# A change to a kernel

A Trainium2 kernel in raw Bass. Each change is traced through the code before it is run; then its result is given, and at the end why.

## The inputs

From the reference program:

~~~python
kernel_name = 'mk_flamingo_gated_d2_seqx_r4_119c44'
~~~

The reference program's inputs, by name, type and shape:

~~~text
x: float32 [4, 512, 256]
ctx_1024: float32 [4, 1601, 256]
g_xattn: float32 [2]
g_ffn: float32 [2]
L0_xattn_Wq_c: float32 [256, 256]
L0_xattn_bq_c: float32 [256]
L0_xattn_Wk_s: float32 [256, 256]
L0_xattn_bk_s: float32 [256]
L0_xattn_Wv_s: float32 [256, 256]
L0_xattn_bv_s: float32 [256]
L0_xattn_Wq_s: float32 [256, 256]
L0_xattn_bq_s: float32 [256]
L0_xattn_Wk_c: float32 [256, 256]
L0_xattn_bk_c: float32 [256]
L0_xattn_Wv_c: float32 [256, 256]
L0_xattn_bv_c: float32 [256]
L0_xattn_Wg: float32 [256, 512]
L0_xattn_bg: float32 [256]
L0_ffn_router_w: float32 [256, 8]
L0_ffn_up_w: float32 [8, 256, 1024]
L0_ffn_down_w: float32 [8, 1024, 256]
L1_xattn_Wq: float32 [256, 256]
L1_xattn_bq: float32 [256]
L1_xattn_Wk: float32 [256, 256]
L1_xattn_bk: float32 [256]
L1_xattn_Wv: float32 [256, 256]
L1_xattn_bv: float32 [256]
L1_xattn_Wo: float32 [256, 256]
L1_xattn_bo: float32 [256]
L1_ffn_gate_w: float32 [256, 8]
L1_ffn_gate_b: float32 [8]
L1_ffn_w1: float32 [8, 256, 1024]
L1_ffn_b1: float32 [8, 1024]
L1_ffn_w2: float32 [8, 1024, 256]
L1_ffn_b2: float32 [8, 256]
~~~

## The kernel

This version passes the check below. Parts that the changes do not touch are left out, as marked.

~~~python
from contextlib import ExitStack
import numpy as np
import concourse.bass as bass
from concourse import mybir
F32 = mybir.dt.float32
F16 = mybir.dt.float16
I32 = mybir.dt.int32
F32R = mybir.dt.float32r
ALU = mybir.AluOpType
ACT = mybir.ActivationFunctionType
AX = mybir.AxisListType
P = 128
BATCH, TOK, D = 4, 512, 256
CTX = 1601
KD = D // P
TT = TOK // P
NT = BATCH * TT
CHUNKS = 4
CW = 2 * -(-CTX // (2 * CHUNKS))
CTXP = CHUNKS * CW
CLAST = CTX - (CHUNKS - 1) * CW
CT = -(-CTX // P)
CREM = CTX - (CT - 1) * P
E, H = 8, 1024
HT = H // P
TOP = (4, 2)
EPS = 1e-5
SCALE = 1.0 / float(np.sqrt(np.float32(D)))
BLOCK = 256
BT = BLOCK // P
NB = BATCH * TOK // BLOCK
M = NB * BT
SPARE = BATCH * TOK
ROWS = SPARE + BLOCK
ROW = D + E
STAGE = 1024
NSTAGE = 3
_COLS = [
# ... lines 39 to 43 left out
COL = {}
# ... lines 45 to 48 left out
NCOL = _at
PAIRED = COL["bk_s"][0], COL["router1"][1]
def f32(ap):
    return ap.bitcast(F32)
class Queue:
    def __init__(self, sem):
        self.sem, self.steps, self.count = sem, [], 0
    def do(self, step, after=()):
        need = {}
        for sem, value in after:
            if value > need.get(sem.name, (None, 0))[1]:
                need[sem.name] = (sem, value)
        self.steps.append((step, list(need.values())))
        self.count += 1
        return (self.sem, self.count)
    def plain(self, step):
        self.steps.append(("plain", step))
    def only_if(self, register, above):
        self.steps.append(("if", register, above, self.count))
    def end_ifs(self):
        self.steps.append(("end", self.count))
    def last(self):
        return (self.sem, self.count)
    def emit(self, engine):
        self.at, self.registers = 0, {}
        self._emit(engine, {}, 0)
    def _emit(self, engine, passed, depth):
        while self.at < len(self.steps):
# ... lines 77 to 82 left out
            elif entry[0] == "if":
                _, register, above, count = entry
                with engine.If(self.registers[register] > above):
                    self._emit(engine, dict(passed), depth + 1)
                end = self.steps[self.at][1]
                if end > count:
                    with engine.Else():
                        if count:
                            engine.wait_ge(self.sem, count)
                        engine.nop().then_inc(self.sem, end - count)
                if depth:
                    return
                self.at += 1
            else:
                step, need = entry
                for sem, value in need:
                    if passed.get(sem.name, 0) < value:
                        engine.wait_ge(sem, value)
                        passed[sem.name] = value
                step(engine).then_inc(self.sem, 1)
class Loads:
    def __init__(self):
        self.steps, self.total = [], {}
    def do(self, dst, src, sem, after=()):
        self.total[sem.name] = self.total.get(sem.name, 0) + 16
        self.steps.append((dst, src, sem, list(after)))
        return (sem, self.total[sem.name])
    def emit(self, engine):
        passed = {}
        for dst, src, sem, after in self.steps:
            for s, value in after:
                if passed.get(s.name, 0) < value:
                    engine.wait_ge(s, value)
                    passed[s.name] = value
            engine.dma_start(dst, src).then_inc(sem, 16)
class Buf:
    def __init__(self, *aps):
        self.aps = aps
        self.ready, self.free = [], []
    @property
    def hi(self):
        return self.aps[0]
    @property
    def lo(self):
        return self.aps[1]
    @property
    def ap(self):
        return self.aps[0]
class Ring:
    def __init__(self, bufs):
        self.bufs, self.n = bufs, 0
    def take(self):
        b = self.bufs[self.n % len(self.bufs)]
        self.n += 1
        return b
def build(nc, t, out):
    ctx = ExitStack()
    with ctx:
        def sem(name):
            return ctx.enter_context(nc.semaphore(name))
        pe, act, dve, pool = (Queue(sem(f"{n}_steps")) for n in ("pe", "act", "dve", "pool"))
        loads = Loads()
        engines = (pe, act, dve, pool)
        def sb(name, shape, dtype=F32, stack=ctx):
            return stack.enter_context(nc.sbuf_tensor(name, shape, dtype))
        def pair(name, shape, stack=ctx):
            hi, lo = sb(name + "_hi", shape, F32R, stack), sb(name + "_lo", shape, F32R, stack)
            whole = tuple(slice(None) for _ in shape)
            return Buf(hi[whole], lo[whole])
        ps = ctx.enter_context(nc.psum_tensor("banks", [P, 8, 512], F32))
        small = sb("small", [P, NCOL])
# ... lines 154 to 161 left out
        before, ones, places, tiles_m = (half[:, i * P:i * P + n] for i, n in enumerate((P, P, P, M)))
        xn = Buf(sb("xn", [P, TT, ROW])[:, :, :])
        turned = pair("turned", [P, KD, TOK])
        chosen = sb("chosen", [P, NT, E], F16)
        earlier = sb("earlier", [P, NT + 1, E], F16)
        lists = sb("lists", [P, E * M])
        shared = [sb(f"onehot{i}", [P, E * P], F16) for i in range(2)]
        onehot = Ring([Buf(s[:, :].rearrange("p (e q) -> p e q", e=E)) for s in shared])
        pairwise = shared[0][:, :].bitcast(F32)
        above, same = (pairwise[:, i * TT * E * E:(i + 1) * TT * E * E].rearrange("p (t a b) -> p t a b", t=TT, a=E)
# ... lines 172 to 185 left out
            def __init__(self, name):
                self.stats = sb(name + "_stats", [P, TT, 6])
                self.moments = sb(name + "_moments", [P, TT, 2])
                self.rstd = sb(name + "_rstd", [P, TT])
                self.free = []
# ... lines 191 to 195 left out
        s_acc = [sem(f"residual_out{i}") for i in range(2)]
        slots = Ring([Buf(stage[:, i, :]) for i in range(NSTAGE)])
        for i, s in enumerate(slots.bufs):
            s.sem = sem(f"stage{i}_in")
        def col(name, i=None, n=1):
            a, b = COL[name]
            return small[:, a:b] if i is None else small[:, a + i:a + i + n]
        ident = col("ident")
        t_small = loads.do(small[:, :], t["small"], s_small)
        t_half = loads.do(half[:, :], t["half"], s_half)
        t_b2 = loads.do(b2[:, :], t["b2"], s_b2)
        rows_d = [nc.dram_tensor(f"rows{i}", (ROWS, ROW), F32, kind="Internal").ap() for i in range(2)]
        acc_d = [nc.dram_tensor("residual0", (ROWS, D), F32, kind="Internal").ap(), out]
        t_zero = dve.do(lambda e: e.memset(xn.ap, 0.0))
        for i in range(2):
            for d, w, q in ((rows_d[i], ROW, s_rows[i]), (acc_d[i], D, s_acc[i])):
                z = loads.do(d[SPARE:ROWS, :].rearrange("(t p) d -> p t d", p=P), xn.ap[:, 0:BT, 0:w], q, [t_zero])
                xn.free.append(z)
        t_mh = pool.do(lambda e: e.memset(minus_half[:, :], -0.5))
        t_tanh = act.do(lambda e: e.activation(tanh_g[:, :], col("gates"), ACT.Tanh), [t_small])
        t_bg = dve.do(lambda e: e.tensor_scalar(half_bg[:, :], col("bg"), 0.5, None, ALU.mult), [t_small])
        t_bo = dve.do(lambda e: e.tensor_scalar(bo_g[:, :], col("bo"), tanh_g[:, 1:2], None, ALU.mult), [t_tanh])
        t_sp = dve.do(lambda e: e.tensor_copy(small_p.hi, small[:, PAIRED[0]:PAIRED[1]]), [t_small])
        t_sp = dve.do(lambda e: e.tensor_tensor(small_p.lo, small[:, PAIRED[0]:PAIRED[1]], f32(small_p.hi),
                                                ALU.subtract), [t_sp])
        small_p.ready = [t_sp]
        def pcol(name, i, n):
            a = COL[name][0] - PAIRED[0] + i
            return small_p.hi[:, a:a + n], small_p.lo[:, a:a + n]
        def bring(src, n, hi, lo, after):
            slot = slots.take()
            landed = loads.do(slot.ap[:, :n], src, slot.sem, slot.free)
            view = slot.ap[:, :n]
            if len(hi.shape) == 3:
                view = view.rearrange("p (a b) -> p a b", a=hi.shape[1])
            made = dve.do(lambda e: e.tensor_copy(hi, view), [landed, *after])
            made = pool.do(lambda e: e.tensor_tensor(lo, view, f32(hi), ALU.subtract), [made, *after])
            slot.free = [made]
            return made
        def three(e, dst, lhs, rhs, first, last):
            for n, (a, b) in enumerate(((lhs[0], rhs[0]), (lhs[0], rhs[1]), (lhs[1], rhs[0]))):
                mm = e.matmul(dst, a, b, start=first and n == 0, stop=last and n == 2, skip_group_check=True)
            return mm
        def split(src, hi, lo, after, bias=None):
            if bias is None:
                a = act.do(lambda e: e.activation(hi, src, ACT.Copy), after)
                return dve.do(lambda e: e.tensor_tensor(lo, src, f32(hi), ALU.subtract), [a, *after])
            a = act.do(lambda e: e.activation(hi, src, ACT.Identity, bias=bias), after)
            return dve.do(lambda e: e.scalar_tensor_tensor(lo, src, bias, f32(hi), ALU.add, ALU.subtract), [a, *after])
        def norm_stats(nb, x, ready):
            for i in range(TT):
                v = dve.do(lambda e, i=i: e.bn_stats(nb.stats[:, i, :], x.ap[:, i, :]), [*ready, *nb.free])
                v = dve.do(lambda e, i=i: e.bn_aggr(nb.moments[:, i, :], nb.stats[:, i, :]), [v])
            v = dve.do(lambda e: e.tensor_scalar(nb.rstd[:, :], nb.moments[:, :, 1], EPS, None, ALU.add), [v])
            v = pool.do(lambda e: e.tensor_tensor(nb.rstd[:, :], nb.rstd[:, :], minus_half[:, :], ALU.pow), [v, t_mh])
            for i in range(TT):
                v1 = dve.do(lambda e, i=i: e.tensor_scalar(xn.ap[:, i, 0:D], x.ap[:, i, :], nb.moments[:, i, 0:1],
                                                           nb.rstd[:, i:i + 1], ALU.subtract, ALU.mult), [v, *xn.free])
            xn.ready, xn.free, nb.free = [v1], [], [v1]
        def norm_turn(dst, banks):
            made = []
            for k in range(KD):
                bank = banks.take()
                def turn(e, k=k, bank=bank):
                    for i in range(TT):
                        mm = e.transpose(bank.ap[:, i * P:(i + 1) * P], xn.ap[:, i, k * P:(k + 1) * P], ident)
                    return mm
                m = pe.do(turn, [*xn.ready, *bank.free])
                bank.free = [split(bank.ap, dst.hi[:, k, :], dst.lo[:, k, :], [m, *dst.free])]
                made += bank.free
            xn.free = [m]
            dst.ready, dst.free = made, []
        def barrier():
            return [q.last() for q in engines]
        def attention(layer, start, x_d, x_there):
            st = ExitStack()
            two_way = layer == 0
            n = f"a{layer}_"
            gate_col = tanh_g[:, 2 * 0 + layer:2 * 0 + layer + 1]
            weights = pair(n + "weights", [P, t[f"aw{layer}"].shape[1]], st)
            ctx_c = pair(n + "ctx_cols", [P, KD, CTXP], st)
            ctx_r = pair(n + "ctx_rows", [P, CT, D], st)
            xl = pair(n + "xl", [P, KD, TOK], st)
            s0, s1, s3, s4 = (pair(n + f"cols{i}", [P, KD, TOK], st) for i in range(4))
            s2 = turned
            xs_ = [Buf(sb(n + f"x{i}", [P, TT, D], F32, st)[:, :, :]) for i in range(2)]
            probs = Ring([Buf(sb(n + f"probs{i}", [P, CTXP], F32, st)[:, :]) for i in range(2)])
            pt = Ring([pair(n + f"probs_t{i}", [P, TOK], st) for i in range(3)])
            mixed = Ring([Buf(sb(n + f"mixed{i}", [P, D], F32, st)[:, :]) for i in range(2)])
            work = Buf(sb(n + "work", [P, KD, TOK], F32, st)[:, :, :])
            pc = Buf(sb(n + "pc", [P, TT, TOK], F32, st)[:, :, :]) if two_way else None
            rrow = work.ap[0:1, 0, :]
            rcol = Buf(sb(n + "rcol", [P, TT], F32, st)[:, :])
            NS = 4
            cells = [[Buf(sb(n + f"cell{i}_{j}", [P, 2], F32, st)[:, :]) for j in range(NS)] for i in range(4)]
            top, nbias, sums, rinv = (Ring(c) for c in cells)
            everything = [xl, s0, s1, s3, s4, *xs_, work, rcol, *probs.bufs, *pt.bufs, *mixed.bufs]
            everything += [b for c in cells for b in c] + ([pc] if pc else [])
            for b in everything:
                b.free = list(start)
            s2.free = [*s2.free, *start]
            weights.free = ctx_c.free = ctx_r.free = list(start)
            bank = [Buf(ps[:, i, :]) for i in range(8)]
            for b in bank:
                b.free = list(start)
            banks = Ring(bank[4:7])
            mix_bank = bank[7]
            score_banks = bank[:4]
            def load_weights(i):
                a, b = i * STAGE, (i + 1) * STAGE
                weights.ready = [bring(t[f"aw{layer}"][:, a:b], STAGE, weights.hi[:, a:b], weights.lo[:, a:b], weights.free)]
                w_ready.append(weights.ready)
            w_ready = []
            def wt(i, k, a=0, n=P):
                o = (i * KD + k) * D + a
                return weights.hi[:, o:o + n], weights.lo[:, o:o + n]
            def load_ctx_c(b):
                half = CTXP // 2
                ready = []
                for k in range(KD):
                    for h in range(2):
                        c = slice(h * half, (h + 1) * half)
                        ready = [bring(t["ctx_cols"][b, :, k, c], half, ctx_c.hi[:, k, c], ctx_c.lo[:, k, c], ctx_c.free)]
                ctx_c.ready = ready
            def load_ctx_r(b):
                for a in range(0, CT, 4):
                    m = min(4, CT - a)
                    ready = [bring(t["ctx_rows"][b, :, a:a + m, :], m * D, ctx_r.hi[:, a:a + m, :],
                                   ctx_r.lo[:, a:a + m, :], ctx_r.free)]
                ctx_r.ready = ready
            def load_sel(b, which):
                s4.ready = [bring(t["ctx_picked"][b, which], KD * TOK, s4.hi, s4.lo, s4.free)]
            def project(w, src, dst, bias, ready=None):
                made = []
                for m in range(KD):
                    bk = banks.take()
                    def mms(e, m=m, bk=bk):
                        for k in range(KD):
                            mm = three(e, bk.ap, wt(w, k, m * P), (src.hi[:, k, :], src.lo[:, k, :]), k == 0, k == KD - 1)
                        return mm
                    p = pe.do(mms, [*w_ready[w // 2], *src.ready, *bk.free])
                    bk.free = [split(bk.ap, dst.hi[:, m, :], dst.lo[:, m, :], [p, *dst.free], bias and bias(m))]
                    made += bk.free
                src.free = [p]
                dst.ready, dst.free = made, []
                return p
            def query_bias(q, name):
                bk = banks.take()
                def mms(e):
                    for k in range(KD):
                        mm = three(e, bk.ap[0:1, :], pcol(name, k, 1), (q.hi[:, k, :], q.lo[:, k, :]), k == 0, k == KD - 1)
                    return mm
                p = pe.do(mms, [*small_p.ready, *q.ready, *bk.free])
                a = act.do(lambda e: e.activation(rrow, bk.ap[0:1, :], ACT.Copy), [p, *work.free])
                bk.free = [a]
                bk2 = banks.take()
                def turn(e):
                    for i in range(TT):
                        mm = e.transpose(bk2.ap[:, i:i + 1], rrow[:, i * P:(i + 1) * P], ident[0:1, 0:1])
                    return mm
# ... lines 356 to 366 left out
                def mms(e):
                    for c in range(CHUNKS):
                        for k in range(KD):
                            mm = three(e, ps[:, c, 0:CW], (g.hi[:, k, i * P:(i + 1) * P], g.lo[:, k, i * P:(i + 1) * P]),
                                       (ctx_c.hi[:, k, c * CW:(c + 1) * CW], ctx_c.lo[:, k, c * CW:(c + 1) * CW]),
                                       k == 0, k == KD - 1)
                    return mm
# ... lines 374 to 398 left out
                def turn(kts):
                    bk, dst = banks.take(), pt.take()
                    w = CREM if kts[-1] == CT - 1 else P
                    def mms(e):
                        for j, kt in enumerate(kts):
                            mm = e.transpose(bk.ap[0:w, j * P:(j + 1) * P], o.p.ap[:, kt * P:kt * P + w], ident)
                        return mm
                    p = pe.do(mms, [*o.p.ready, *bk.free])
                    c = len(kts) * P
                    s = split(bk.ap[0:w, 0:c], dst.hi[0:w, 0:c], dst.lo[0:w, 0:c], [p, *dst.free])
                    bk.free, dst.ready, dst.free = [s], [s], []
                    return dst, w, p
                def multiply(kts, dst, w):
                    def mms(e):
                        for j, kt in enumerate(kts):
                            c = slice(j * P, (j + 1) * P)
                            mm = three(e, mix_bank.ap[:, 0:D], (dst.hi[0:w, c], dst.lo[0:w, c]),
                                       (ctx_r.hi[0:w, kt, :], ctx_r.lo[0:w, kt, :]), kt == 0, kt == CT - 1)
                        return mm
                    p = pe.do(mms, [*dst.ready, *ctx_r.ready, *mix_bank.free])
                    dst.free = [p]
                    return p
# ... lines 421 to 433 left out
            def turn_mixed(i, o, dst):
                bk = banks.take()
                def mms(e):
                    for k in range(KD):
                        mm = e.transpose(bk.ap[:, k * P:(k + 1) * P], o.mixed.ap[:, k * P:(k + 1) * P], ident)
                    return mm
                p = pe.do(mms, [*o.mixed.ready, *bk.free])
                c = slice(i * P, (i + 1) * P)
                s = split(bk.ap[:, 0:KD * P].rearrange("p (k q) -> p k q", k=KD), dst.hi[:, :, c], dst.lo[:, :, c],
                          [p, *(dst.free if i == 0 else [])])
                bk.free, o.mixed.free = [s], [p]
                dst.ready = [s]
# ... lines 446 to 460 left out
            def load_x(b):
                xb = xs_[b % 2]
                src = x_d[b * TOK:(b + 1) * TOK, :].rearrange("(t p) d -> p t d", p=P)
                xb.ready, xb.free = [loads.do(xb.ap, src, s_x[b % 2], [*xb.free, *x_there])], []
                return xb
# ... lines 466 to 474 left out
            for b in range(BATCH):
                more = b + 1 < BATCH
                if two_way:
                    WQ, WK, WV, WQS, WKC, WVC, WG = range(7)
                    names = ("bq_c", "bk_s", "bv_s")
                else:
                    WQ, WK, WV, WO = range(4)
# ... lines 482 to 485 left out
                def while_softmax():
                    if two_way:
                        back_keys()
                    if pending:
                        pending()
# ... lines 491 to 495 left out
                        def mms(e, h=h, bk=bk):
                            for j in range(2):
                                c = slice((2 * h + j) * P, (2 * h + j + 1) * P)
                                for k in range(KD):
                                    mm = three(e, bk.ap[:, j * D:(j + 1) * D], (xl.hi[:, k, c], xl.lo[:, k, c]),
                                               wt(WVC, k, 0, D), k == 0 and j == 0, k == KD - 1)
                            return mm
# ... lines 503 to 524 left out
                            def mms(e, i=i, bk=bk):
                                c = slice(i * P, (i + 1) * P)
                                for k in range(KD):
                                    mm = three(e, bk.ap, (s2.hi[:, k, c], s2.lo[:, k, c]),
                                               (s3.hi[:, k, :], s3.lo[:, k, :]), k == 0, k == KD - 1)
                                return mm
# ... lines 531 to 560 left out
                    def turn_pc(j):
                        bk, dst = banks.take(), pt.take()
                        def mms(e):
                            for i in range(TT):
                                mm = e.transpose(bk.ap[:, i * P:(i + 1) * P], pc.ap[:, i, j * P:(j + 1) * P], ident)
                            return mm
                        p = pe.do(mms, [*pc.ready, *bk.free])
                        s = split(bk.ap, dst.hi, dst.lo, [p, *dst.free])
                        bk.free, dst.ready = [s], [s]
                        turned_pc.append((dst, p))
# ... lines 571 to 574 left out
                        def mms(e, j=j, dst=dst):
                            for m in range(KD):
                                o = (j % 2) * D + m * P
                                mm = three(e, acc[m].ap, (s0.hi[:, j // 2, o:o + P], s0.lo[:, j // 2, o:o + P]),
                                           (dst.hi, dst.lo), j == 0, j == TT - 1)
                            return mm
# ... lines 581 to 600 left out
                        def mms(e, m=m, bk=bk):
                            for f in range(2 * KD):
                                src, k = (s1, f) if f < KD else (s3, f - KD)
                                o = (WG * KD + f) * D + m * P
                                mm = three(e, bk.ap, (weights.hi[:, o:o + P], weights.lo[:, o:o + P]),
                                           (src.hi[:, k, :], src.lo[:, k, :]), f == 0, f == 2 * KD - 1)
                            return mm
# ... lines 608 to 623 left out
                        def turn(e, h=h, bk=bk):
                            for j in range(2):
                                c = slice((2 * h + j) * P, (2 * h + j + 1) * P)
                                for k in range(KD):
                                    o = j * D + k * P
                                    mm = e.transpose(bk.ap[:, o:o + P], work.ap[:, k, c], ident)
                            return mm
# ... lines 631 to 641 left out
                        def mms(e, m=m, bk=bk):
                            for k in range(KD):
                                mm = three(e, bk.ap, wt(WV, k, m * P), (s2.hi[:, k, :], s2.lo[:, k, :]), k == 0, k == KD - 1)
                            return mm
# ... lines 646 to 659 left out
                        def mms(e, h=h, bk=bk):
                            for j in range(2):
                                c = slice((2 * h + j) * P, (2 * h + j + 1) * P)
                                for k in range(KD):
                                    mm = three(e, bk.ap[:, j * D:(j + 1) * D], (s1.hi[:, k, c], s1.lo[:, k, c]),
                                               wt(WO, k, 0, D), k == 0 and j == 0, k == KD - 1)
                            return mm
# ... lines 667 to 682 left out
                    def pending(b=b, xb=xb):
                        norm_turn(turned, banks)
                        route(layer, b, xb, banks)
# ... lines 686 to 694 left out
        def route(layer, b, xb, banks):
            bk, bk2 = banks.take(), banks.take()
            def mms(e):
                for k in range(KD):
                    mm = three(e, bk.ap[0:E, :], pcol(f"router{layer}", k * E, E),
                               (turned.hi[:, k, :], turned.lo[:, k, :]), k == 0, k == KD - 1)
                return mm
# ... lines 702 to 705 left out
            def turn(e):
                for i in range(TT):
                    mm = e.transpose(bk2.ap[:, i * E:(i + 1) * E], logits_row[:, i * P:(i + 1) * P], ident[0:E, 0:E])
                return mm
            p = pe.do(turn, [a, *bk2.free])
            lg = bk2.ap[:, 0:TT * E].rearrange("p (t e) -> p t e", e=E)
            if layer == 0:
                v = dve.do(lambda e: e.tensor_copy(logits[:, :, :], lg), [p, *routed])
            else:
                gb = col("gate_b").unsqueeze(1).to_broadcast([P, TT, E])
                v = dve.do(lambda e: e.tensor_tensor(logits[:, :, :], lg, gb, ALU.add), [p, *routed])
# ... lines 717 to 729 left out
            gate_col = tanh_g[:, 2 + layer:3 + layer]
            weights = xn.ap[:, :, D:ROW]
            v6 = dve.do(lambda e: e.tensor_tensor(logits[:, :, :], logits[:, :, :],
                                                  peak[:, :].unsqueeze(2).to_broadcast([P, TT, E]), ALU.subtract),
                        [v0, v1, v2])
            a = act.do(lambda e: e.activation(logits[:, :, :], logits[:, :, :], ACT.Exp), [v6])
# ... lines 736 to 743 left out
            if layer == 1:
                bk3 = banks.take()
                def turn(e):
                    for i in range(TT):
                        mm = e.transpose(bk3.ap[0:E, i * P:(i + 1) * P], xn.ap[:, i, D:ROW], ident)
                    return mm
                p = pe.do(turn, [t_w, *bk3.free])
# ... lines 751 to 753 left out
                for h in range(2):
                    bk = banks.take()
                    def mms(e, h=h, bk=bk):
                        for j in range(2):
                            c = slice((2 * h + j) * P, (2 * h + j + 1) * P)
                            mm = e.matmul(bk.ap[:, j * D:(j + 1) * D], logits_row[:, c], b2[:, :],
                                          start=j == 0, stop=True, skip_group_check=True)
                        return mm
# ... lines 762 to 768 left out
            if b == 0:
                v = dve.do(lambda e: e.memset(earlier[:, 0, :], 0.0), routed)
            else:
                v = routed[0]
            for i in range(b * TT, (b + 1) * TT):
                v = dve.do(lambda e, i=i: e.tensor_tensor(earlier[:, i + 1, :], earlier[:, i, :], chosen[:, i, :], ALU.add),
                           [v, t_ch])
            bk = banks.take()
            def mms(e):
                i = b * TT
                e.matmul(bk.ap[:, 0:TT * E], before, chosen[:, i:i + TT, :].rearrange("p t e -> p (t e)"), start=True,
                         stop=False, skip_group_check=True)
                return e.matmul(bk.ap[:, 0:TT * E], ones, earlier[:, i:i + TT, :].rearrange("p t e -> p (t e)"),
                                start=False, stop=True, skip_group_check=True)
# ... lines 783 to 791 left out
            v2 = dve.do(lambda e: e.tensor_copy(part_h[:, :, :].rearrange("p t e -> p (t e)"), part_i[:, :]), [v2])
            bk = banks.take()
            for i in range(TT):
                tok = col("token", b * TT + i)
# ... lines 796 to 798 left out
                v3 = dve.do(lambda e, i=i, tok=tok: e.tensor_scalar(tokens_at[:, i, :, :], tokens_at[:, i, :, :], tok,
                                                                    None, ALU.mult), [v3])
                oh = onehot.take()
                v4 = dve.do(lambda e, i=i, oh=oh: e.tensor_tensor(
                    oh.ap, places.unsqueeze(1).to_broadcast([P, E, P]),
                    part_h[:, i, :].unsqueeze(2).to_broadcast([P, E, P]), ALU.is_equal), [v2, *oh.free])
                def mms(e, i=i, oh=oh):
                    for x_ in range(E):
                        mm = e.matmul(bk.ap[:, x_ * M:(x_ + 1) * M], oh.ap[:, x_, :], tokens_at[:, i, x_, :],
                                      start=i == 0 and x_ == 0, stop=i == TT - 1, skip_group_check=True)
                    return mm
                p = pe.do(mms, [v3, v4, *(bk.free if i == 0 else [])])
                oh.free = [p]
            if b == 0:
                v = dve.do(lambda e: e.tensor_copy(lists[:, :], bk.ap[:, 0:E * M]), [p, *routed])
            else:
                v = dve.do(lambda e: e.tensor_tensor(lists[:, :], lists[:, :], bk.ap[:, 0:E * M], ALU.add), [p, *routed])
            bk.free = [v]
            routed[:] = [v, p, *routed[2:]]
        def finish_lists(banks):
            bk = banks.take()
            p = pe.do(lambda e: e.matmul(bk.ap[:, 0:E], ones, earlier[:, NT, :], start=True, stop=True,
                                         skip_group_check=True), [*routed, *bk.free])
            c = dve.do(lambda e: e.tensor_copy(counts_i[:, :], bk.ap[0:1, 0:E]), [p, *routed])
            bk.free = [c]
            spare = col("spare").unsqueeze(1).to_broadcast([P, E * NB, BT])
            ls = lists[:, :].rearrange("p (a t) -> p a t", t=BT)
            t_ = place3.rearrange("p (a t) -> p a t", t=BT)
            v = dve.do(lambda e: e.scalar_tensor_tensor(t_, ls, 0.0, spare, ALU.is_equal, ALU.mult), [*routed])
            v = dve.do(lambda e: e.scalar_tensor_tensor(list_i[:, :], lists[:, :], -1.0, place3, ALU.add, ALU.add), [v])
            return [v], [c]
        def experts(layer, start, list_ready, counts_ready):
            st = ExitStack()
            n = f"m{layer}_"
            gelu = (ACT.Gelu_apprx_tanh, ACT.Gelu)[layer]
            up_d, down_d = t[f"up{layer}"], t[f"down{layer}"]
            ups = [pair(n + f"up{i}", [P, KD, H], st) for i in range(2)]
            downs = [pair(n + f"down{i}", [P, HT, D], st) for i in range(2)]
            gathered = Ring([Buf(sb(n + f"gathered{i}", [P, BT, ROW], F32, st)[:, :, :]) for i in range(2)])
            xt = pair(n + "xt", [P, KD, BLOCK], st)
            act_out = Ring([Buf(sb(n + f"act_out{i}", [P, BLOCK], F32, st)[:, :]) for i in range(3)])
            hidden = [pair(n + f"hidden{f}", [P, BLOCK], st) for f in range(HT)]
            y = Buf(sb(n + "y", [P, BT, D], F32, st)[:, :, :])
            w_now, w_prev = (Buf(sb(n + f"w{i}", [P, BT], F32, st)[:, :]) for i in range(2))
            i_now, i_prev, i_out = (Buf(sb(n + f"i{i}", [P, BT], I32, st)[:, :]) for i in range(3))
            for b in (*ups, *downs, *gathered.bufs, xt, *act_out.bufs, *hidden, y, w_now, w_prev, i_now, i_prev, i_out):
                b.free = list(start)
            bank = [Buf(ps[:, i, :]) for i in range(8)]
            for b in bank:
                b.free = list(start)
            up_banks = Ring(bank[0:5])
            x_bank, y_bank = bank[5], bank[6]
            s_gather, s_add = sem(n + "gathered"), sem(n + "added")
            rows_ready = (s_rows[layer], loads.total[s_rows[layer].name])
            acc_ready = (s_acc[layer], loads.total[s_acc[layer].name])
            def load_expert(e_, piece):
                u, d = ups[e_ % 2], downs[e_ % 2]
                if piece < KD:
                    src = up_d[e_].rearrange("(k p) f -> p k f", p=P)[:, piece, :]
                    u.ready = [bring(src, H, u.hi[:, piece, :], u.lo[:, piece, :], u.free)]
                else:
                    h = HT // 2
                    a = (piece - KD) * h
                    src = down_d[e_].rearrange("(f p) d -> p f d", p=P)[:, a:a + h, :]
                    d.ready = [bring(src, h * D, d.hi[:, a:a + h, :], d.lo[:, a:a + h, :], d.free)]
            def counters(e, r):
                r["gathers"], r["adds"] = e.alloc_register(n + "gathers"), e.alloc_register(n + "adds")
                e.reg_mov(r["gathers"], 0)
                e.reg_mov(r["adds"], 0)
            pool.plain(counters)
            def gather(e_, j):
                g = gathered.take()
                rows = [list_i[:, e_ * M + j * BT + i:e_ * M + j * BT + i + 1] for i in range(BT)]
                def step(e):
                    for i in range(BT):
                        e.indirect_dma_start(out=g.ap[:, i, :], out_offset=None, in_=rows_d[layer],
                                             in_offset=bass.IndirectOffsetOnAxis(ap=rows[i], axis=0)).then_inc(s_gather, 16)
                    e.reg_add(pool.registers["gathers"], pool.registers["gathers"], 16 * BT)
                    e.wait_ge(pool.sem, before_step)
                    return e.nop()
                before_step = pool.count
                pool.do(step, [*list_ready, rows_ready, *g.free])
                return g
            def gather_done(g):
                def step(e):
                    e.wait_ge(s_gather, e.snap(pool.registers["gathers"]))
                    e.wait_ge(pool.sem, before_step)
                    return e.nop()
                before_step = pool.count
                g.ready, g.free = [pool.do(step)], []
            def add_done():
                def step(e):
                    e.wait_ge(s_add, e.snap(pool.registers["adds"]))
                    e.wait_ge(pool.sem, before_step)
                    return e.nop()
                before_step = pool.count
                return pool.do(step)
            def add(after):
                def step(e):
                    for i in range(BT):
                        e.indirect_dma_start(out=acc_d[layer], out_offset=bass.IndirectOffsetOnAxis(ap=i_out.ap[:, i:i + 1], axis=0),
                                             in_=y.ap[:, i, :], in_offset=None, compute_op=ALU.add).then_inc(s_add, 16)
                    e.reg_add(pool.registers["adds"], pool.registers["adds"], 16 * BT)
                    e.wait_ge(pool.sem, before_step)
                    return e.nop()
                before_step = pool.count
                pool.do(step, [acc_ready, *y.ready, *i_out.ready, *after])
            def now_is_before():
                w_prev.ready = [dve.do(lambda e: e.tensor_copy(w_prev.ap, w_now.ap), [*w_prev.free, *w_now.ready])]
                i_prev.ready = [dve.do(lambda e: e.tensor_copy(i_prev.ap, i_now.ap), [*i_prev.free, *i_now.ready])]
            def block_in(e_, j, g):
                now_is_before()
                v = dve.do(lambda e: e.tensor_copy(w_now.ap, g.ap[:, :, D + e_]), [*w_prev.ready, *g.ready])
                w_now.ready = [v]
                o = e_ * M + j * BT
                v2 = dve.do(lambda e: e.tensor_copy(i_now.ap, list_i[:, o:o + BT]), [*i_prev.ready, *list_ready])
                i_now.ready = [v2]
                def turn(e):
                    for i in range(BT):
                        for k in range(KD):
                            c = k * BLOCK + i * P
                            mm = e.transpose(x_bank.ap[:, c:c + P], g.ap[:, i, k * P:(k + 1) * P], ident)
                    return mm
                p = pe.do(turn, [*g.ready, *x_bank.free])
                g.free = [v, p]
                src = x_bank.ap.rearrange("p (k t) -> p k t", k=KD)
                x_bank.free = [split(src, xt.hi, xt.lo, [p, *xt.free])]
                xt.ready = x_bank.free
            def up(e_, f):
                u, bk, a_, hb = ups[e_ % 2], up_banks.take(), act_out.take(), hidden[f]
                fs = slice(f * P, (f + 1) * P)
                dst = bk.ap[:, 0:BLOCK]
                def mms(e):
                    for k in range(KD):
                        mm = three(e, dst, (u.hi[:, k, fs], u.lo[:, k, fs]), (xt.hi[:, k, :], xt.lo[:, k, :]),
                                   k == 0, k == KD - 1)
                    return mm
                p = pe.do(mms, [*u.ready, *xt.ready, *bk.free])
                bias = {} if layer == 0 else {"bias": col("b1", e_ * HT + f)}
                a = act.do(lambda e: e.activation(a_.ap, dst, gelu, **bias), [p, *a_.free])
                bk.free = [a]
                a2 = act.do(lambda e: e.activation(hb.hi, a_.ap, ACT.Copy), [a, *hb.free])
                v = dve.do(lambda e: e.tensor_tensor(hb.lo, a_.ap, f32(hb.hi), ALU.subtract), [a2, *hb.free])
                a_.free, hb.ready, xt.free, u.free = [v], [v], [p], [p]
            def down(e_, f):
                d, hb = downs[e_ % 2], hidden[f]
                def mms(e):
                    for i in range(BT):
                        mm = three(e, y_bank.ap[:, i * D:(i + 1) * D], (hb.hi[:, i * P:(i + 1) * P], hb.lo[:, i * P:(i + 1) * P]),
                                   (d.hi[:, f, :], d.lo[:, f, :]), f == 0 and i == 0, f == HT - 1)
                    return mm
                p = pe.do(mms, [*d.ready, *hb.ready, *y_bank.free])
                hb.free = d.free = y_bank.ready = [p]
            def block_out():
                for i in range(BT):
                    a = act.do(lambda e, i=i: e.activation(y.ap[:, i, :], y_bank.ap[:, i * D:(i + 1) * D], ACT.Copy,
                                                           scale=w_prev.ap[:, i:i + 1]),
                               [*y_bank.ready, *w_prev.ready, *y.free])
                v = dve.do(lambda e: e.tensor_copy(i_out.ap, i_prev.ap), [*i_prev.ready, *y.free])
                y_bank.free, w_prev.free, i_prev.free, y.ready, i_out.ready = [a], [a], [v], [a], [v]
            y.ready = [pool.do(lambda e: e.memset(y.ap, 0.0), y.free)]
            spare = col("spare")
            for b in (i_out, i_now):
                b.ready = [dve.do(lambda e, b=b: e.tensor_scalar(b.ap, spare, -1.0, None, ALU.add), [t_small, *b.free])]
            w_now.ready = [dve.do(lambda e: e.memset(w_now.ap, 0.0), w_now.free)]
            for piece in range(4):
                load_expert(0, piece)
            for q in (pe, act, dve, pool):
                def get_counts(e, r, q=q):
                    for sem_, value in counts_ready:
                        e.wait_ge(sem_, value)
                    for e_ in range(E):
                        r[e_] = e.snap(e.value_load(counts_i[0:1, e_:e_ + 1], min_val=0, max_val=BATCH * TOK))
                q.plain(get_counts)
            add([])
            for e_ in range(E):
                for j in range(NB):
                    first = e_ == 0 and j == 0
                    if j:
                        for q in engines:
                            q.only_if(e_, BLOCK * j)
                    g = gather(e_, j)
                    if not first:
                        t_done = add_done()
                        add([t_done])
                        gather_done(g)
                        y.free = [add_done()]
                    else:
                        gather_done(g)
                    block_in(e_, j, g)
                    ups_, downs_ = list(range(HT)), list(range(HT))
                    before_e = e_ if j else e_ - 1
                    if not first:
                        for _ in range(3):
                            down(before_e, downs_.pop(0))
                    for _ in range(HT):
                        f = ups_.pop(0)
                        up(e_, f)
                        if not first and downs_:
                            down(before_e, downs_.pop(0))
                            if not downs_:
                                block_out()
                        if j == 0 and e_ + 1 < E and f in (1, 3):
                            load_expert(e_ + 1, f // 2)
                    if j == 0 and e_ + 1 < E:
                        load_expert(e_ + 1, 2)
                        load_expert(e_ + 1, 3)
                for q in engines:
                    q.end_ifs()
            t_done = add_done()
            add([t_done])
            y.free = [add_done()]
            now_is_before()
            for f in range(HT):
                down(E - 1, f)
            block_out()
            add(y.free)
            t_done = add_done()
            routed[:] = [t_done, t_done]
            st.close()
            return t_done
        done = attention(0, [], t["x"], [])
        done = experts(0, *done)
        done = attention(1, barrier(), acc_d[0], [done])
        done = experts(1, *done)
        block = ctx.enter_context(nc.Block())
        @block.sync
        def _(e):
            loads.emit(e)
            e.wait_ge(*done)
        @block.tensor
        def _(e):
            pe.emit(e)
        @block.scalar
        def _(e):
            act.emit(e)
        @block.vector
        def _(e):
            dve.emit(e)
        @block.gpsimd
        def _(e):
            pool.emit(e)
def columns(w):
    a, b = w.shape
    return w.reshape(a // P, P, b).transpose(1, 0, 2).reshape(P, -1)
def kernel(**inputs):
# ... lines 1045 to 1049 left out
    ctx = g["ctx_1024"]
    padded = np.concatenate([ctx, np.repeat(ctx[:, -1:], CTXP - CTX, axis=1)], axis=1)
    a["ctx_cols"] = padded.transpose(0, 2, 1).reshape(BATCH, KD, P, CTXP).transpose(0, 2, 1, 3)
    rows = np.concatenate([ctx, np.repeat(ctx[:, -1:], CT * P - CTX, axis=1)], axis=1)
    a["ctx_rows"] = rows.reshape(BATCH, CT, P, D).transpose(0, 2, 1, 3)
    one = np.float32(1)
    pos = (np.arange(TOK, dtype=np.float32) + np.float32(0.5)) * np.float32(CTX / TOK) - np.float32(0.5)
    pos = np.clip(pos, np.float32(0), np.float32(CTX - 1))
    lo = np.floor(pos).astype(np.int32)
    hi = np.minimum(lo + 1, CTX - 1)
    share = pos - lo.astype(np.float32)
    picked = np.stack([ctx[:, lo], ctx[:, hi]], axis=1)
    a["ctx_picked"] = picked.transpose(0, 1, 3, 2).reshape(BATCH, 2, KD, P, TOK).transpose(0, 1, 3, 2, 4).reshape(
        BATCH, 2, P, KD * TOK)
    L0, L1 = "L0_xattn_", "L1_xattn_"
    a["aw0"] = np.concatenate([columns(w) for w in (
        g[L0 + "Wq_c"].T, g[L0 + "Wk_s"], g[L0 + "Wv_s"].T, g[L0 + "Wq_s"].T, g[L0 + "Wk_c"].T, g[L0 + "Wv_c"].T,
        g[L0 + "Wg"].T)], axis=1)
    a["aw1"] = np.concatenate([columns(w) for w in (
        g[L1 + "Wq"].T, g[L1 + "Wk"], g[L1 + "Wv"].T, g[L1 + "Wo"].T)], axis=1)
    a["up0"], a["down0"] = g["L0_ffn_up_w"], g["L0_ffn_down_w"]
    a["up1"], a["down1"] = g["L1_ffn_w1"], g["L1_ffn_w2"]
    a["b2"] = g["L1_ffn_b2"]
    def vec(v):
        return v.reshape(-1, P).T
    def rows_of(v):
        return np.broadcast_to(v.reshape(1, -1), (P, v.size))
    parts = {
        "bq_c": vec(g[L0 + "bq_c"]), "bv_s": vec(g[L0 + "bv_s"]), "bq_s": vec(g[L0 + "bq_s"]), "bk_c": vec(g[L0 + "bk_c"]),
        "bv_c": vec(g[L0 + "bv_c"]), "bg": vec(g[L0 + "bg"]), "bq1": vec(g[L1 + "bq"]), "bv1": vec(g[L1 + "bv"]),
        "b1": vec(g["L1_ffn_b1"]), "mixing": np.concatenate([vec(one - share), vec(share)], axis=1),
        "gates": rows_of(np.concatenate([g["g_xattn"], g["g_ffn"]])),
        "lower": rows_of(np.tril(np.ones((E, E), np.float32), -1)), "gate_b": rows_of(g["L1_ffn_gate_b"]),
        "token": (np.arange(NT, dtype=np.float32)[None, :] * P + np.arange(P, dtype=np.float32)[:, None] + 1),
        "spare": (SPARE + 1 + np.arange(BT, dtype=np.float32)[None, :] * P + np.arange(P, dtype=np.float32)[:, None]),
        "bk_s": vec(g[L0 + "bk_s"]), "bk1": vec(g[L1 + "bk"]), "router0": columns(g["L0_ffn_router_w"]),
        "router1": columns(g["L1_ffn_gate_w"]), "bo": rows_of(g[L1 + "bo"]), "ident": np.eye(P, dtype=np.float32),
    }
    a["small"] = np.concatenate([parts[n] for n, _ in _COLS], axis=1)
    a["half"] = np.concatenate([np.triu(np.ones((P, P)), 1), np.ones((P, P)), np.tile(np.arange(P), (P, 1)),
                                np.tile(np.arange(M), (P, 1))], axis=1).astype(np.float16)
    nc = _bacc.Bacc("TRN2", target_bir_lowering=False, num_devices=1)
    arrays, handles = {}, {}
    for name, v in a.items():
        v = np.ascontiguousarray(v)
        arrays[f"in_{name}"] = v
        handles[name] = nc.dram_tensor(f"in_{name}", v.shape, mybir.dt.from_np(v.dtype), kind="ExternalInput").ap()
    out = nc.dram_tensor("out_x", (ROWS, D), F32, kind="ExternalOutput").ap()
# ... lines 1098 to 1101 left out
~~~

## The check

Each version is built for the chip and then run in the instruction-level simulator with its race detector on. The run must end, and the outputs must be finite and agree with the reference within bounds. A version can fail by a data race, a semaphore race, a deadlock, NaN or inf, wrong values, a read of memory that it has not written, or a refusal by the build. The simulator fills memory that was never written with NaN and refuses most reads of bytes that still belong to an earlier tile.

## Change 1, to the kernel above

~~~diff
--- before.py
+++ after.py
@@ -222,14 +222,14 @@
         def pcol(name, i, n):
             a = COL[name][0] - PAIRED[0] + i
             return small_p.hi[:, a:a + n], small_p.lo[:, a:a + n]
-        def bring(src, n, hi, lo, after):
+        def bring(src, n, hi, lo, after, second=pool):
             slot = slots.take()
             landed = loads.do(slot.ap[:, :n], src, slot.sem, slot.free)
             view = slot.ap[:, :n]
             if len(hi.shape) == 3:
                 view = view.rearrange("p (a b) -> p a b", a=hi.shape[1])
             made = dve.do(lambda e: e.tensor_copy(hi, view), [landed, *after])
-            made = pool.do(lambda e: e.tensor_tensor(lo, view, f32(hi), ALU.subtract), [made, *after])
+            made = second.do(lambda e: e.tensor_tensor(lo, view, f32(hi), ALU.subtract), [made, *after])
             slot.free = [made]
             return made
         def three(e, dst, lhs, rhs, first, last):
@@ -834,21 +834,25 @@
             up_d, down_d = t[f"up{layer}"], t[f"down{layer}"]
             ups = [pair(n + f"up{i}", [P, KD, H], st) for i in range(2)]
             downs = [pair(n + f"down{i}", [P, HT, D], st) for i in range(2)]
-            gathered = Ring([Buf(sb(n + f"gathered{i}", [P, BT, ROW], F32, st)[:, :, :]) for i in range(2)])
+            firsts, others = ([Buf(sb(n + f"{w}{i}", [P, BT, ROW], F32, st)[:, :, :]) for i in range(2)]
+                              for w in ("first_block", "other_block"))
+            for i in range(2):
+                firsts[i].sem, others[i].sem = sem(n + f"first_in{i}"), sem(n + f"other_in{i}")
+                firsts[i].count = 0
             xt = pair(n + "xt", [P, KD, BLOCK], st)
             act_out = Ring([Buf(sb(n + f"act_out{i}", [P, BLOCK], F32, st)[:, :]) for i in range(3)])
             hidden = [pair(n + f"hidden{f}", [P, BLOCK], st) for f in range(HT)]
             y = Buf(sb(n + "y", [P, BT, D], F32, st)[:, :, :])
             w_now, w_prev = (Buf(sb(n + f"w{i}", [P, BT], F32, st)[:, :]) for i in range(2))
             i_now, i_prev, i_out = (Buf(sb(n + f"i{i}", [P, BT], I32, st)[:, :]) for i in range(3))
-            for b in (*ups, *downs, *gathered.bufs, xt, *act_out.bufs, *hidden, y, w_now, w_prev, i_now, i_prev, i_out):
+            for b in (*ups, *downs, *firsts, *others, xt, *act_out.bufs, *hidden, y, w_now, w_prev, i_now, i_prev, i_out):
                 b.free = list(start)
             bank = [Buf(ps[:, i, :]) for i in range(8)]
             for b in bank:
                 b.free = list(start)
             up_banks = Ring(bank[0:5])
             x_bank, y_bank = bank[5], bank[6]
-            s_gather, s_add = sem(n + "gathered"), sem(n + "added")
+            s_add = sem(n + "added")
             rows_ready = (s_rows[layer], loads.total[s_rows[layer].name])
             acc_ready = (s_acc[layer], loads.total[s_acc[layer].name])
             def load_expert(e_, piece):
@@ -860,32 +864,42 @@
                     h = HT // 2
                     a = (piece - KD) * h
                     src = down_d[e_].rearrange("(f p) d -> p f d", p=P)[:, a:a + h, :]
-                    d.ready = [bring(src, h * D, d.hi[:, a:a + h, :], d.lo[:, a:a + h, :], d.free)]
+                    d.ready = [bring(src, h * D, d.hi[:, a:a + h, :], d.lo[:, a:a + h, :], d.free, dve)]
             def counters(e, r):
-                r["gathers"], r["adds"] = e.alloc_register(n + "gathers"), e.alloc_register(n + "adds")
-                e.reg_mov(r["gathers"], 0)
-                e.reg_mov(r["adds"], 0)
+                for key in ("adds", "others0", "others1"):
+                    r[key] = e.alloc_register(n + key)
+                    e.reg_mov(r[key], 0)
             pool.plain(counters)
+            def others_in(i):
+                def step(e):
+                    e.wait_ge(others[i].sem, e.snap(pool.registers[f"others{i}"]))
+                    e.wait_ge(pool.sem, before_step)
+                    return e.nop()
+                before_step = pool.count
+                return pool.do(step)
+            def gather_done(e_, j):
+                g = others[j % 2] if j else firsts[e_ % 2]
+                g.ready = [others_in(j % 2) if j else (g.sem, g.count)]
+                return g
             def gather(e_, j):
-                g = gathered.take()
+                g = others[j % 2] if j else firsts[e_ % 2]
                 rows = [list_i[:, e_ * M + j * BT + i:e_ * M + j * BT + i + 1] for i in range(BT)]
                 def step(e):
                     for i in range(BT):
                         e.indirect_dma_start(out=g.ap[:, i, :], out_offset=None, in_=rows_d[layer],
-                                             in_offset=bass.IndirectOffsetOnAxis(ap=rows[i], axis=0)).then_inc(s_gather, 16)
-                    e.reg_add(pool.registers["gathers"], pool.registers["gathers"], 16 * BT)
+                                             in_offset=bass.IndirectOffsetOnAxis(ap=rows[i], axis=0)).then_inc(g.sem, 16)
+                    if j:
+                        r = pool.registers[f"others{j % 2}"]
+                        e.reg_add(r, r, 16 * BT)
                     e.wait_ge(pool.sem, before_step)
                     return e.nop()
+                landed = []
+                if j and not (e_ == 0 and j <= 2):
+                    landed = [others_in(j % 2)]
                 before_step = pool.count
-                pool.do(step, [*list_ready, rows_ready, *g.free])
-                return g
-            def gather_done(g):
-                def step(e):
-                    e.wait_ge(s_gather, e.snap(pool.registers["gathers"]))
-                    e.wait_ge(pool.sem, before_step)
-                    return e.nop()
-                before_step = pool.count
-                g.ready, g.free = [pool.do(step)], []
+                pool.do(step, [*list_ready, rows_ready, *landed, *g.free])
+                if j == 0:
+                    g.count += 16 * BT
             def add_done():
                 def step(e):
                     e.wait_ge(s_add, e.snap(pool.registers["adds"]))
@@ -893,7 +907,7 @@
                     return e.nop()
                 before_step = pool.count
                 return pool.do(step)
-            def add(after):
+            def add():
                 def step(e):
                     for i in range(BT):
                         e.indirect_dma_start(out=acc_d[layer], out_offset=bass.IndirectOffsetOnAxis(ap=i_out.ap[:, i:i + 1], axis=0),
@@ -902,7 +916,7 @@
                     e.wait_ge(pool.sem, before_step)
                     return e.nop()
                 before_step = pool.count
-                pool.do(step, [acc_ready, *y.ready, *i_out.ready, *after])
+                pool.do(step, [acc_ready, *y.ready, *i_out.ready])
             def now_is_before():
                 w_prev.ready = [dve.do(lambda e: e.tensor_copy(w_prev.ap, w_now.ap), [*w_prev.free, *w_now.ready])]
                 i_prev.ready = [dve.do(lambda e: e.tensor_copy(i_prev.ap, i_now.ap), [*i_prev.free, *i_now.ready])]
@@ -970,21 +984,21 @@
                     for e_ in range(E):
                         r[e_] = e.snap(e.value_load(counts_i[0:1, e_:e_ + 1], min_val=0, max_val=BATCH * TOK))
                 q.plain(get_counts)
-            add([])
+            add()
+            for j in range(3):
+                gather(0, j)
             for e_ in range(E):
                 for j in range(NB):
                     first = e_ == 0 and j == 0
                     if j:
                         for q in engines:
                             q.only_if(e_, BLOCK * j)
-                    g = gather(e_, j)
-                    if not first:
-                        t_done = add_done()
-                        add([t_done])
-                        gather_done(g)
-                        y.free = [add_done()]
-                    else:
-                        gather_done(g)
+                    g = gather_done(e_, j)
+                    if j + 1 < NB and not (e_ == 0 and j <= 1):
+                        gather(e_, j + 1)
+                    if j == 0 and e_ + 1 < E:
+                        gather(e_ + 1, 0)
+                    y.free = [add_done()]
                     block_in(e_, j, g)
                     ups_, downs_ = list(range(HT)), list(range(HT))
                     before_e = e_ if j else e_ - 1
@@ -998,21 +1012,18 @@
                             down(before_e, downs_.pop(0))
                             if not downs_:
                                 block_out()
-                        if j == 0 and e_ + 1 < E and f in (1, 3):
-                            load_expert(e_ + 1, f // 2)
-                    if j == 0 and e_ + 1 < E:
-                        load_expert(e_ + 1, 2)
-                        load_expert(e_ + 1, 3)
+                        if j == 0 and e_ + 1 < E and f in (0, 2, 4, 5):
+                            load_expert(e_ + 1, (0, 2, 4, 5).index(f))
+                    if not first:
+                        add()
                 for q in engines:
                     q.end_ifs()
-            t_done = add_done()
-            add([t_done])
             y.free = [add_done()]
             now_is_before()
             for f in range(HT):
                 down(E - 1, f)
             block_out()
-            add(y.free)
+            add()
             t_done = add_done()
             routed[:] = [t_done, t_done]
             st.close()
~~~

### Trace

1. The diff, hunk by hunk.
   - `bring` gains `second=pool`, the engine that makes `lo`.
   - The ring of two `gathered` tiles becomes `firsts[0..1]` and `others[0..1]`, each with its own semaphore; `s_gather` goes.
   - `load_expert` passes `dve` as `second` for the down pieces.
   - `counters` allocates three registers on Pool.
   - New `others_in`; `gather_done(e_, j)` and `gather(e_, j)` rewritten.
   - `add` loses `after`.
   - The block loop: gathers run one block ahead, `add()` moves to the end of a block, weight loads move to f in (0, 2, 4, 5).
   - The tail drops one `add_done`/`add`.

2. `bring` on DVE: `second.do(... tensor_tensor(lo, view, f32(hi), ALU.subtract), [made, *after])`. All operands are in SBUF, and `split` already writes F32R from DVE. `slot.free = [made]` covers both readers, since the second step waits on the `tensor_copy`. In later experts, `d.ready` names the last piece; both down pieces are on one queue with counted steps. Fine.

3. Space. Two more tiles of 2 * 264 * 4 = 2112 bytes add 4224 bytes. The expert stack holds about 96 KiB (ups 32768, downs 32768, hidden 16384, the rest small), and attention layer 0 about 170 KB in the same place. Small growth. Six more semaphores against the 256 on the core, of which some are reserved, is small too.

4. Constants: NB = 2048 / 256 = 8, BT = 2, M = 16, HT = 8. Does piece 2 overwrite a down matrix still in use? At e_ with j = 0, expert e_+1 uses `downs[(e_+1) % 2]`, the buffer of e_-1, whose last downs run in this block. Three go before the loop, leaving five: f = 0, 1, 2, 3, 4 pop one each. At f = 4 the pop precedes the load, so `d.free` is the eighth down's step. Pieces 2 and 3 go at f = 4 and 5. Exactly closed. The ups pieces at f = 0 and 2 wait on the last `up` of e_-1.

5. The first-block gathers. `gather(0, 0)` gives `firsts[0].count` 32; `gather(1, 0)`, issued in expert 0, gives `firsts[1]` 32; `gather(2, 0)`, in expert 1, gives `firsts[0]` 64. `gather_done(2, 0)` reads 64. Can the increments towards 64 meet the wait for 32? `gather(2, 0)` waits `g.free = [v, p]` of `block_in(0, 0)`, and both v on DVE and p on PE waited for 32 first. All 32 increments of a pair are required, so the warning about two DMAs sharing a semaphore does not bite. The last one, `gather(7, 0)` in expert 6, is read in expert 7.

6. The other gathers. Up front: (0, 1) to `others[1]` and (0, 2) to `others[0]`, registers 32 and 32. In expert 0, j = 2 issues (0, 3) with `others_in(1)` first. In expert 1, j = 0 issues (1, 1) with `others_in(1)`, and its `g.free` names `block_in(0, 7)`. If block 7 was skipped, the `Else` in `_emit` waits for `count` and then adds the missing steps, so earlier reads are covered. A gather never consumed, such as (0, 1) for a small expert, is awaited by the `others_in` before reuse. `reg_add` sits inside the same branch as the DMA, so register and semaphore agree. Rows beyond a count use the spare rows from `finish_lists`, zeroed at the start. In bounds and written.

7. Adds. The initial `add()` raises "adds" to 32 and block (0, 0) waits for it. Block (e_, j) then sets `y.free = [add_done()]`, `block_out` writes `y` and `i_out` after it, and `add()` waits on `y.ready` and `i_out.ready`. Two accumulates into `acc_d` are never in flight from successive blocks: the next `y` waits for the previous add. Skipped blocks leave the pending output to the next executed one, as `w_prev` and `i_prev` are copied at that time. At the tail, `y.free = [add_done()]`, downs, `block_out`, `add()`, `t_done`. Complete.

8. Deadlock: every static wait names a step traced earlier, and the register waits match issued DMAs. No cycle appears.

9. The end of a layer: is every gather awaited before the tiles are released? The removed code put `gather_done(g)` in the block that issued the gather. Now block j of expert 7 issues `gather(7, j + 1)`, and its wait comes from `gather_done(7, j + 1)`, inside `only_if(7, BLOCK * (j + 1))`, or from the next `others_in` of that tile. No expert 8 follows. With a count of 1000, blocks 0 to 3 run, block 3 issues (7, 4) into `others[0]`, and block 4 is skipped. Up to a count of 1792 one gather is always left over. With four of eight experts chosen per token, about 1024 is the typical count.

10. What follows that gather: `add_done()` on `s_add`, `add()`, `add_done()`, `st.close()`. None waits on `others[i].sem`. Then `attention(1, barrier(), ...)`, and `barrier()` lists the four queue counts; the gather's queue step is `e.nop()` after issue, not landing.

11. Are the bytes reused? Within the stack, `others` begins at 65536 + 4224 = 69760 and ends at 73984. Layer 1's attention puts weights at 0 to 16384, `ctx_c` to 42112, `ctx_r` to 68736 and `xl` from 68736 to 76928. With one stack base, `xl` covers both tiles. Its writes are in omitted lines, while the printed `b.free = list(start)` gives it only the barrier.

12. Could the later add's semaphore order the gather? The Trainium skill's DMA page says that two DMAs through one queue are not ordered and that the completion semaphore is the author's ordering. It also says the increment is strongly ordered behind earlier writes of that SDMA engine, and that on SWDGE all 16 engines post one. So the final `s_add` count may in fact imply landing on silicon. Whether the race detector credits this is not shown; by the gather's own semaphore, nothing orders it. In time the gather lands a whole block earlier, so values should hold.

13. Weighing. Steps 2 to 8 close. The riskiest place is the leftover prefetch of expert 7 in layer 0, released and overwritten by layer 1's attention with no wait on `others[i].sem`. It would be met on nearly any routing, as a write against a write in SBUF. The forecast is a data race, with real doubt because the later add on the same Pool queue may be taken as ordering it.

Verdict before the run: it fails with a data race (chance of passing: 40 in 100).

### Result

The version passed the check.

## Why change 1 passed

A near version failed with a data race:

~~~text
RaceCondition: Single-core race (core 0)
WRITE(m0_other_block1) without proper synchronization with prior op WRITE(m0_other_block1) that updates m0_other_in1 to 80, but this WRITE only waited on m0_other_in1 >= 64. Both are SDMA packets (numbered per (queue, engine) ring, over the whole run, in the order their producers registered them): prior is packets on SWDGE queue 0 (qPoolDynamic) engines 0,1,2,3,4,5,6,7,8,9,10,11,12,13,14,15 (#20 on engine 0); current is packets on SWDGE queue 0 (qPoolDynamic) engines 0,1,2,3,4,5,6,7,8,9,10,11,12,13,14,15 (#24 on engine 0): same ring (engine 0), but no packet from #20 up to (not including) #24  [cut]
[cut]
~~~

From that version to this one (the hunks that bear on the fault; 2 others are left out):

~~~diff
--- before.py
+++ after.py
@@ -871,4 +871,15 @@
                     e.reg_mov(r[key], 0)
             pool.plain(counters)
+            def others_in(i):
+                def step(e):
+                    e.wait_ge(others[i].sem, e.snap(pool.registers[f"others{i}"]))
+                    e.wait_ge(pool.sem, before_step)
+                    return e.nop()
+                before_step = pool.count
+                return pool.do(step)
+            def gather_done(e_, j):
+                g = others[j % 2] if j else firsts[e_ % 2]
+                g.ready = [others_in(j % 2) if j else (g.sem, g.count)]
+                return g
             def gather(e_, j):
                 g = others[j % 2] if j else firsts[e_ % 2]
@@ -883,20 +894,11 @@
                     e.wait_ge(pool.sem, before_step)
                     return e.nop()
+                landed = []
+                if j and not (e_ == 0 and j <= 2):
+                    landed = [others_in(j % 2)]
                 before_step = pool.count
-                pool.do(step, [*list_ready, rows_ready, *g.free])
+                pool.do(step, [*list_ready, rows_ready, *landed, *g.free])
                 if j == 0:
                     g.count += 16 * BT
-            def gather_done(e_, j):
-                g = others[j % 2] if j else firsts[e_ % 2]
-                if j == 0:
-                    g.ready = [(g.sem, g.count)]
-                    return g
-                def step(e):
-                    e.wait_ge(g.sem, e.snap(pool.registers[f"others{j % 2}"]))
-                    e.wait_ge(pool.sem, before_step)
-                    return e.nop()
-                before_step = pool.count
-                g.ready = [pool.do(step)]
-                return g
             def add_done():
                 def step(e):
~~~

The place most easily broken is the prefetch into `others`. Block j issues `gather(e_, j + 1)`, but block j + 1 may be skipped by `only_if`, and `gather_done` for that gather is skipped with it. The next gather into the same tile then has only `g.free`, which names the readers in the last traced block on that tile, run or skipped. The `Else` branch supplies missing queue counts; it does not wait for a DMA.

The near version's message shows the missing wait: a write to `m0_other_block1` had waited for 64 while the earlier write took `m0_other_in1` to 80, the first 16 of the next pair. That pair was likely the prefetch for a skipped block. The line that decides is `landed = [others_in(j % 2)]`: Pool waits on `others[i].sem` for the register's full total, whatever ran, before reissuing. The DMA page gives the rule: two DMAs through the same engine are not ordered, and the full completion increment is.

Expert 7's leftover gather is likely covered by the tail. An `add()` is issued after it and `add_done()` waits for all of `s_add`; that step is in `barrier()`. The DMA page says all 16 SWDGE engines post, each increment landing only after that engine's earlier writes. The message's "same ring" wording suggests that the checker also looks at later packets, but it is cut.

On a chip. No chip run of this version is shown, and a pass in the simulator leaves that open.

The trace in hindsight. Steps 9 to 11 correctly found that the last prefetch has no wait of its own before `st.close()`. Step 10's "None waits on `others[i].sem`" is true, but it was used as if only that semaphore could show landing. Its list of what follows the gather is also short of one `add()` and one `add_done()`, since the block that issues the gather ends with its own `add()`. Step 12 then stated the page's rule that reaches the opposite end: a strongly ordered increment follows every earlier write of its SDMA engine, and SWDGE posts on all 16. It was set aside on a doubt about the checker, and step 13 forecast a race from it.

Under that rule the printed tail points to a pass, though whether the checker credits it is not shown. `add()` follows the last gather on Pool, `t_done = add_done()` waits for the full "adds" total, and `barrier()` takes `pool.last()`, which lies after that step. Every buffer on the stack of layer 1's attention starts from that barrier. Step 10's remark that the gather's own step is an `e.nop()` after issue is true but does not matter once the later add is awaited.

Step 6 did name the real protection, `others_in` before reuse, though in one clause. The byte sums of step 11 recount correctly.

To carry over. When a prefetch may go unconsumed because its consumer is conditional, check that the next write to that tile waits for the prefetch itself. At release, also count a full wait on a later SWDGE DMA of the same queue, whose increments land after earlier writes of the same engines.
